# A change to a kernel

A Trainium2 kernel in raw Bass. Each change is traced through the code before it is run; then its result is given, and at the end why.

## The inputs

From the reference program:

~~~python
kernel_name = 'mk_seq_preln_d1_jaxref_r8_92be91'
_drawn_inputs = setup_inputs
def setup_inputs(seed: int=0):
    np.random.seed(seed)
    _w = jnp.asarray
    def _L0_attn_setup():
        import jax, jax.numpy as jnp
        import numpy as np
        B, L, D = (2, 256, 256)
        H, HK = (32, 8)
        HD = D // H
        W = 128
        key = jax.random.key(seed)
        ks = jax.random.split(key, 5)
        s = 1.0 / np.sqrt(D).astype(np.float32)
        return {'x': jax.random.normal(ks[0], (B, L, D), jnp.float32), 'wq': jax.random.normal(ks[1], (D, D), jnp.float32) * s, 'wk': jax.random.normal(ks[2], (D, HK * HD), jnp.float32) * s, 'wv': jax.random.normal(ks[3], (D, HK * HD), jnp.float32) * s, 'wo': jax.random.normal(ks[4], (D, D), jnp.float32) * s}
    _L0_attn_in = _L0_attn_setup()
    def _L0_ffn_setup():
        import jax, jax.numpy as jnp
        import numpy as np
        E, TOPK, H, I, NSH = (8, 2, 256, 640, 2)
        B, S = (2, 128)
        key = jax.random.key(seed)
        ks = jax.random.split(key, 8)
        sc = 0.02
        return {'x': jax.random.normal(ks[0], (B, S, H), dtype=jnp.float32), 'w_router': jax.random.normal(ks[1], (E, H), dtype=jnp.float32), 'wg': jax.random.normal(ks[2], (E, I, H), dtype=jnp.float32) * sc, 'wu': jax.random.normal(ks[3], (E, I, H), dtype=jnp.float32) * sc, 'wd': jax.random.normal(ks[4], (E, H, I), dtype=jnp.float32) * sc, 'sg': jax.random.normal(ks[5], (NSH, I, H), dtype=jnp.float32) * sc, 'su': jax.random.normal(ks[6], (NSH, I, H), dtype=jnp.float32) * sc, 'sd': jax.random.normal(ks[7], (NSH, H, I), dtype=jnp.float32) * sc}
    _L0_ffn_in = _L0_ffn_setup()
    _d = {'L0_attn_x': _L0_attn_in['x'], 'L0_attn_wq': _L0_attn_in['wq'], 'L0_attn_wk': _L0_attn_in['wk'], 'L0_attn_wv': _L0_attn_in['wv'], 'L0_attn_wo': _L0_attn_in['wo'], 'L0_ffn_w_router': _L0_ffn_in['w_router'], 'L0_ffn_wg': _L0_ffn_in['wg'], 'L0_ffn_wu': _L0_ffn_in['wu'], 'L0_ffn_wd': _L0_ffn_in['wd'], 'L0_ffn_sg': _L0_ffn_in['sg'], 'L0_ffn_su': _L0_ffn_in['su'], 'L0_ffn_sd': _L0_ffn_in['sd']}
    _x0 = _d['L0_attn_x']
    _d['L0_attn_x'] = jax.random.normal(jax.random.fold_in(jax.random.key(seed), 1), (2, 1024, 256), dtype=_x0.dtype)
    del _x0
    return _d
def setup_inputs(seed=0):
    import zlib
    import numpy as np
    out = dict(_drawn_inputs(seed))
    spreads = {}
    factors = {'L0_ffn_w_router': 3.41, 'L0_ffn_wg': 2.991, 'L0_ffn_wu': 2.963, 'L0_ffn_wd': 2.961}
    for name, (base, spread) in spreads.items():
        noise = np.random.default_rng([zlib.crc32(name.encode()), seed]).standard_normal(out[name].shape)
        drawn = base * np.exp(spread * noise) if base else spread * noise
        out[name] = jnp.asarray(drawn.astype(out[name].dtype))
    for name, factor in factors.items():
        out[name] = (out[name] * factor).astype(out[name].dtype)
    return out
~~~

## The kernel

This version passes the check below. Parts that the changes do not touch are left out, as marked.

~~~python
from contextlib import ExitStack
import numpy as np
import concourse.bass as bass
from concourse import mybir
P = 128
B, L, D = 2, 1024, 256
T = B * L
NT = T // P
H, KV, HD = 32, 8, 8
REP = H // KV
BAND = 128
E, TOPK, I, NSH = 8, 2, 640, 2
KD = D // P
KI = I // P
NC = 4
CT = T // NC
# ... lines 17 to 22 left out
BOUNDED = 40.0
ROUNDING = 1.02
TWO_ONES = 1.0 + 0x3F80 / 2.0 ** 23
PARTS = 3
# ... lines 27 to 31 left out
HALF = P // 2
assert PAIR_ROWS + FIRST_PART <= HALF
# ... lines 34 to 36 left out
assert KI * D == BW
# ... lines 38 to 50 left out
FIRST = 1
# ... lines 52 to 73 left out
def exponentials():
    plain = iter([(PLAIN, a, kt) for a in range(QP) for kt in plain_of(a)])
    special = {j: (kind, a, None) for kind, where in ((MIXED, MIXED_AT), (MERGED, MERGED_AT)) for a, j in enumerate(where)}
    return [special[j] if j in special else next(plain) for j in range(len(special) + sum(len(plain_of(a)) for a in range(QP)))]
EXPS = exponentials()
# ... lines 79 to 94 left out
def issue_order():
    order = [e for products, _ in TURNS for e in products if isinstance(e, int)]
# ... lines 97 to 99 left out
ISSUE = issue_order()
ISSUE_NO = {e: i for i, e in enumerate(ISSUE)}
def buffers():
    buf = {}
    for i, e in enumerate(ISSUE):
# ... lines 105 to 133 left out
def value_order():
    order = [v for back in range(2) for _, values in TURNS for v in values if len(v) == 2 + back]
    order = [unit(*v[0:2]) for v in order]
    assert sorted(order) == list(range(UNITS))
    return {k: i for i, k in enumerate(order)}
# ... lines 139 to 142 left out
NMERGE = 2 * QP
def masks_before(k):
    a, kt = UNIT[k]
    m = 3 + 4 * (a - 1)
    if kt in plain_of(a):
        return None
    if a == 0:
        return {source_of(0): 2, own_of(0): 3}[k]
    return {below_of(a): m + 2, source_of(a): m + 3, own_of(a): m + 4}[k]
STEPS = NSH * KI
XT_BANK = (4, 6, 6, 6)
FIRST_O = (6, 2 * BUF[NEXP - 3])
TURN = {1: -1, 2: 6, 3: 13}
def turned(step, after):
# ... lines 157 to 162 stand in the diff
    k_scr = nc.dram_tensor("k_scr", [PARTS, NG * HD, L], BF16).ap()
    shift_scr = nc.dram_tensor("shift_scr", [NG, SHIFT_ROWS, REP * KT, P], BF16).ap()
    w_scr = nc.dram_tensor("w_scr", [E * BLOCKS, P, 2, BW], F32).ap()
    o_scr = nc.dram_tensor("o_scr", [QC, NG, REP, 2 * HD, CT], F32).ap()
    xn_scr = nc.dram_tensor("xn_scr", [T + P, D], F32).ap()
    ctx = ExitStack()
    with ctx:
        def sb(name, shape, dt=F32):
            return ctx.enter_context(nc.sbuf_tensor(name, shape, dt))[tuple(slice(None) for _ in shape)]
        def sem(name):
            return ctx.enter_context(nc.semaphore(name))
        xres = sb("xres", [P, NT, D])
        ident = sb("ident", [P, P])
        stats = sb("stats", [P, TPC, 6])
# ... lines 177 to 191 left out
        column = sb("column", [P, P])
# ... lines 193 to 206 left out
        before = sb("before", [P, P], BF16)
# ... lines 208 to 215 left out
        def at(name, shape, dt, word):
            return nc.alloc_sbuf_tensor_at(name, shape, dt, offset=start + 4 * word)[tuple(slice(None) for _ in shape)]
# ... lines 218 to 224 left out
        parts = at("parts", [P, 2, 3, PARTS, CT], BF16, 0)
# ... lines 226 to 278 left out
        kst = carve(2 * L // 2).bitcast(BF16).rearrange("p (s k) -> p s k", s=2)
# ... lines 280 to 284 left out
        norm_row = carve(6)
# ... lines 286 to 295 left out
        hidT = x2_words[:, 4 * D:4 * D + 2 * 2 * I].rearrange("p (s w k t) -> p s w k t", s=2, w=2, k=KI)
# ... lines 297 to 300 left out
        ps = ctx.enter_context(nc.psum_tensor("ps", [P, 8, 512], F32))[:, :, :]
# ... lines 302 to 321 left out
        c_xlo, s_hi, s_split, e_xlo, e_hThi, r_pos, r_pos_hot, r_place = (sem(n) for n in (
            "c_xlo", "s_hi", "s_split", "e_xlo", "e_hThi", "r_pos", "r_pos_hot", "r_place"))
        s_gu, s_act, s_hid, s_down, s_out = (sem(n) for n in ("s_gu", "s_act", "s_hid", "s_down", "s_out"))
        e_in = [sem("e_in0"), sem("e_in1")]
        e_tx, e_xT, e_gu, e_act, e_hid, e_th, e_hT, e_mm, e_y = (sem(n) for n in (
            "e_tx", "e_xT", "e_gu", "e_act", "e_hid", "e_th", "e_hT", "e_mm", "e_y"))
# ... lines 328 to 331 left out
        shift_low, shift_high = sem("shift_low"), sem("shift_high")
# ... lines 333 to 337 left out
        a_sq, a_norm, u_norm, u_top, u_root, u_row, u_flag = (sem(n) for n in (
            "a_sq", "a_norm", "u_norm", "u_top", "u_root", "u_row", "u_flag"))
        u_shift, u_step, a_normax = sem("u_shift"), sem("u_step"), sem("a_normax")
# ... lines 341 to 353 left out
        def layernorm(eng, src, dst, base, n0, xn_done, round_, sums=True):
# ... lines 355 to 369 left out
            for t in range(TPC):
                last = nc.vector.tensor_scalar(dst(t), src(t), meanvar[:, t, 0:1], rstd[:, t:t + 1],
                                               ALU.subtract, ALU.mult)
# ... lines 373 to 391 left out
        def store_parts(eng, c):
            b, qc = divmod(c, QC)
            for m in range(3):
# ... lines 395 to 397 left out
                eng.dma_start(rows.rearrange("a r t -> r a t"), parts[0:r, qc, m, :, :]).then_inc(qk_stored[qc], 16)
        @block.sync
        def _(sp):
# ... lines 401 to 404 left out
            for one in (*qk_stored, m_scores, shift_stored, *o_stored, c_proj, c_kept, m_shift, s_hid, s_out, e_xT,
                        e_hid, e_hT, e_y, e_xlo, e_mm, *w_stored, a_vsb, a_normax, c_lsb):
# ... lines 407 to 424 left out
            def load_stack(n, s):
                for half in range(2):
                    x0, r0 = half * (REP // 2 * L), half * HALF + FIRST_PART
                    for r, m in enumerate(PARTNERS):
# ... lines 429 to 431 left out
                        sp.dma_start(kst[r0:r0 + m * HD, s, :],
# ... lines 433 to 446 left out
            def load_shift(n, s, landed):
                for half in range(2):
                    r0, n0 = half * HALF + 1, half * (REP // 2 * KT)
# ... lines 450 to 567 left out
        def _(pool):
# ... lines 569 to 578 left out
            for p, rows in enumerate((xn_scr, out)):
                pool.dma_start(rows[T:T + P, :], zero).then_inc(e_added[p], 16)
            step(nc.gpsimd.memset(headsum[:, :, :], 1.0))
            for w, rows in enumerate((REP * HD, HD)):
# ... lines 583 to 599 left out
            nc.gpsimd.iota(column[:, :], [[1, P]], base=0, channel_multiplier=0,
# ... lines 601 to 607 left out
            nc.gpsimd.iota(prio[:, :, :], [[0, NT], [-1, E]], base=E, channel_multiplier=0,
                           allow_small_or_imprecise_dtypes=True).then_inc(const, 1)
            pool.wait_ge(a_xn, 2)
            step(nc.gpsimd.memset(vaug[:, :, :, :], 0.0))
            nc.gpsimd.memset(vaug[:, :, :, HD:2 * HD], 1.0).then_inc(vaug_ready, 1)
            pool.wait_ge(vaug_ready, 1)
            nc.gpsimd.memset(kst[:, :, :].bitcast(F32), TWO_ONES).then_inc(const, 1)
            pool.wait_ge(qst_zero, 1)
            pool.wait_ge(const, N_CONST)
            for half in range(2):
                pool.dma_start(qst[half * HALF:half * HALF + 1, :, :, :], kst[8 + 2 * half:10 + 2 * half, :, :]) \
                    .then_inc(qst_ones, 16)
            pool.wait_ge(a_xn, NC)
            for side, own in enumerate((True, False)):
                step(nc.gpsimd.memset(keep[:, side, :], 1.0))
# ... lines 623 to 629 stand in the diff
                                         base=(KT - 1) * P, pattern=[[-1, wide]], channel_multiplier=1))
            nc.gpsimd.affine_select(out=bandmask[:, :], in_=bandmask[:, :], compare_op=ALU.is_ge, fill=0.0,
                                    base=BAND - (KT - 1) * P, pattern=[[1, wide]], channel_multiplier=-1) \
                .then_inc(band_ready, 1)
            def keep_part(dst, src, own):
                nc.gpsimd.affine_select(
                    out=dst, in_=src, compare_op=ALU.is_ge if own else ALU.is_gt, fill=0.0, base=0,
                    pattern=[[0, REP], [-1 if own else 1, P]], channel_multiplier=1 if own else -1).then_inc(masked, 1)
            def exp_done(n, e):
                wait_apart(pool, s_free, n * NEXP + (BUFS + e + 1))
            def mask_pair(n, a):
                left, right = slice(0, P), slice(P, QW)
                both, own = prob[:, SLOT[source_of(a)]], prob[:, SLOT[own_of(a)]]
                exp_done(n, MERGED_AT[a])
# ... lines 644 to 700 left out
        def _(act):
# ... lines 702 to 705 left out
            def xT1_out(c):
                act.wait_ge(a_tp, c + 1)
                for k in range(KD if c else 1):
                    nc.scalar.copy(x1T[:, c % 2, k, :], ps[:, k, :]).then_inc(a_xT, 1)
            def first_parts(c, between):
# ... lines 711 to 713 left out
                def first(m):
                    act.wait_ge(a_proj, c * 3 + m + 1)
                    nc.scalar.copy(parts[0:rows(m), qc, m, 0, :], ps[0:rows(m), 2 + m, :]).then_inc(a_p0, 1)
                    if m == 2:
                        between()
                    act.wait_ge(a_p0, c * 3 + m + 1)
                    nc.scalar.activation(squares[0:rows(m), qc, m, :], parts[0:rows(m), qc, m, 0, :], ACT.Square) \
                        .then_inc(a_sq, 1)
                def second(m):
                    act.wait_ge(a_rem, c * 3 + m + 1)
                    nc.scalar.copy(parts[0:rows(m), qc, m, 1, :], rem[0:rows(m), qc, m, :]).then_inc(a_p1, 1)
# ... lines 725 to 733 left out
            def values_out(c):
# ... lines 735 to 737 left out
                nc.scalar.copy(vaug[:, b * KV:(b + 1) * KV, qc * TPC:(qc + 1) * TPC, 0:HD],
                               ps[:, 5, 0:TPC * KV * HD].rearrange("p (t g d) -> p g t d", t=TPC, g=KV)).then_inc(a_vsb, 1)
            act.dma_start(xres[:, TPC // 2:TPC, :], x[TPC // 2 * P:TPC * P, :].rearrange("(t p) d -> p t d", p=P)) \
                .then_inc(x_in[0], 16)
            for dst, w in ((wq_sb, wq), (wk_sb, wk), (wv_sb, wv), (wo_sb, wo), (wr_sb, wr)):
                act.dma_start(dst, w.rearrange("(k p) n -> p k n", p=P)).then_inc(wq_in if w is wq else w_in, 16)
            root(1)
            xT1_out(0)
            root(2)
            for c in range(NC):
                first_parts(c, (lambda: xT1_out(c + 1)) if c + 1 < NC else (lambda: None))
                if c + 2 < NC:
                    root(c + 3)
                values_out(c)
            act.wait_ge(u_top, 1)
            nc.scalar.activation(norm_row[0:1, 3:4], norm_row[0:1, 2:3], ACT.Sqrt).then_inc(u_root, 1)
            act.wait_ge(const, N_CONST)
# ... lines 755 to 761 stand in the diff
                first = (SLOT[k0] * REP * 2 + side0) * P
                apart_by = (SLOT[k1] * REP * 2 + side1) * P - first
                flat = prob.rearrange("p c h q -> p (c h q)")[:, first:first + 2 * apart_by]
                return flat.rearrange("p (s x) -> p s x", s=2)[:, :, 0:REP * QW] \
                    .rearrange("p s (h y) -> p h s y", y=QW)[:, :, :, 0:P]
            act.sem_inc(p_free, UNITS)
            for n in range(NG):
                for e, (kind, a, kt) in enumerate(EXPS):
                    for k in slots_written(e):
                        back, v = tenant_before(k)
                        act.wait_ge(p_free, n * UNITS + (UNITS * (1 - back) + VALUE_NO[v] + 1))
                    if kind == MERGED:
                        act.wait_ge(merged, n * NMERGE + (2 * a + 2))
                    else:
# ... lines 776 to 791 left out
            def x2_out(c):
                act.wait_ge(c_tp, c + 1)
                for k in range(KD):
                    nc.scalar.copy(x2T[:, 0, k, ds(c * CT, CT)], ps[:, XT_BANK[c] + k, :]).then_inc(c_xT, 1)
                act.dma_start(xn_scr[ds(c * CT, CT), :].rearrange("(t p) d -> p t d", p=P), xnc if c else xnc_first) \
                    .then_inc(c_kept, 16)
            def shared(c):
                for q in range(STEPS):
# ... lines 800 to 804 left out
                    nc.scalar.copy(hsh[:, q % HR, 0, :], hsf[:, q % 2, :]).then_inc(s_hi, 1)
# ... lines 806 to 816 left out
            def xT_out(j, p):
                act.wait_ge(e_tx, j + 1)
                nc.scalar.copy(xsT[:, p, 0], ps[:, 7, 0:D].rearrange("p (k t) -> p k t", k=KD)).then_inc(e_xT, 1)
            def hT_out(j, p):
                act.wait_ge(e_th, j + 1)
                nc.scalar.copy(hidT[:, p, 0].rearrange("p k t -> p (k t)"),
                               ps[:, 4:6, :].rearrange("p b n -> p (b n)")[:, 0:I]).then_inc(e_hThi, 1)
            def gate(j, p):
                act.wait_ge(e_gu, j + 1)
                nc.scalar.activation(gact[:, p, :], ps[:, 0:3, :].rearrange("p b n -> p (b n)")[:, 0:I], ACT.Silu) \
                    .then_inc(e_act, 1)
            xT_out(0, 0)
            xT_out(1, 1)
            gate(0, 0)
            def pair(i):
                for p in range(2):
                    j = i * 2 + p
                    hT_out(j, p)
                    gate(j + 1, 1 - p)
                    xT_out(j + 2, p)
            act.wait_ge(r_tiles, 5)
# ... lines 838 to 844 stand in the diff
            dve.sem_inc(a_p1, 3)
            dve.sem_inc(acc_free, 2)
            dve.sem_inc(y_free, 1)
            nc.vector.memset(squares[KV * HD:P, :, 2, :], 0.0).then_inc(first_const, 1)
            nc.vector.memset(qst[:, :, :, :].bitcast(F32), 0.0).then_inc(qst_zero, 1)
            def rows_of(c, t):
                return xres[:, c * TPC + t, :]
            def row_stats(c, tiles):
                if 0 in tiles:
                    dve.wait_ge(x_in[c], 16 if c else 32)
                for t in tiles:
                    nc.vector.bn_stats(stats[:, t, :], rows_of(c, t)).then_inc(dve_step, 1)
            def row_variances(c):
                for t in range(TPC):
                    wait_apart(dve, dve_step, c * A_LN + t + 1)
# ... lines 860 to 862 left out
            def rows_out(c):
# ... lines 864 to 866 left out
                for t in range(TPC):
                    nc.vector.tensor_scalar(xn1[:, c % 2, t, :], rows_of(c, t), meanvar[:, t, 0:1], rstd[:, t:t + 1],
                                            ALU.subtract, ALU.mult).then_inc(a_xn if t == TPC - 1 else dve_step, 1)
            def last_parts(c, ahead):
                qc = c % QC
                rows = lambda m: P if m < 2 else KV * HD
                def left_over(m):
                    r = rows(m)
                    dve.wait_ge(a_p0, c * 3 + m + 1)
                    nc.vector.tensor_tensor(rem[0:r, qc, m, :], ps[0:r, 2 + m, :], parts[0:r, qc, m, 0, :],
                                            ALU.subtract).then_inc(a_rem, 1)
# ... lines 878 to 881 left out
                def third(m):
                    r = rows(m)
                    dve.wait_ge(a_p1, c * 3 + (m + 1 + 3))
                    nc.vector.tensor_tensor(parts[0:r, qc, m, 2, :], rem[0:r, qc, m, :], parts[0:r, qc, m, 1, :],
                                            ALU.subtract).then_inc(a_p2, 1)
# ... lines 887 to 909 left out
            dve.wait_ge(a_tp, 1)
            nc.vector.tensor_copy(x1T[:, 0, 1, :], ps[:, 1, :]).then_inc(a_xT, 1)
            row_stats(1, range(TPC))
            row_variances(1)
            rows_out(1)
            for c in range(NC):
                last_parts(c, c + 2 < NC)
            dve.wait_ge(a_p2, NC * 3)
            dve.wait_ge(const, N_CONST)
            dve.wait_ge(u_row, 1)
            nc.vector.reduce_max(norm_row[0:1, 0:1], ps[0:1, 7, 0:64], AX)
            nc.vector.reduce_max(norm_row[0:1, 1:2], ps[0:1, 7, 64:96], AX).then_inc(u_step, 1)
            dve.wait_ge(u_step, 1)
            nc.vector.tensor_tensor(norm_row[0:1, 2:3], norm_row[0:1, 0:1], norm_row[0:1, 1:2], ALU.mult) \
                .then_inc(u_step, 1)
# ... lines 925 to 940 stand in the diff
                dve.wait_ge(band_ready, 1)
                with dve.Fori(0, NG) as g:
                    for q in range(REP * KT):
                        wait_apart(dve, m_scores, g * (REP * KT) + (q + 1) + FIRST)
                        w0 = (KT - 1 - q % KT) * P
                        nc.vector.tensor_tensor_reduce(
                            out=maxjunk[:, q % 2, :], in0=ps[:, 2 * (q % 2):2 * (q % 2) + 2, :].rearrange("p b n -> p (b n)"),
                            in1=bandmask[:, w0:w0 + L], scale=1.0, scalar=-3.0e38, op0=ALU.add, op1=ALU.max,
                            accum_out=rowmax[:, q:q + 1]).then_inc(m_free, 1)
                    dve.wait_ge(m_t, g + 1)
                    dve.wait_ge(shift_stored, g * 16 + (32 + FIRST))
                    nc.vector.tensor_scalar(shift[0:REP * KT, 0, :], ps[0:REP * KT, 7, 0:P], -1.0, None, ALU.mult) \
                        .then_inc(m_step, 1)
                    dve.wait_ge(m_step, g + 1)
                    nc.vector.scalar_tensor_tensor(out=shift[0:REP * KT, 1, :], in0=ps[0:REP * KT, 7, 0:P], scalar=-1.0,
                                                   in1=shift[0:REP * KT, 0, :], op0=ALU.mult, op1=ALU.subtract) \
# ... lines 957 to 964 left out
            def merge_pair(g, a):
                sides = slice(0 if a else 1, 2)
                for bank in range(2):
                    if bank == 0:
                        wait_apart(dve, s_ready, g * NEXP + (ISSUE_NO[MERGED_AT[a]] + 1))
                    wait_apart(dve, x_ready, g * NMERGE + (2 * a + bank + 1))
                    into = ps[:, 2 * BUF[MERGED_AT[a]] + bank, :].rearrange("p (h s q) -> p h s q", h=2, s=2)[:, :, sides, :]
# ... lines 972 to 974 left out
            def split(n, p, into, stored):
# ... lines 976 to 980 left out
                nc.vector.tensor_tensor(lo, raw[:, p, :], hi.bitcast(F32), ALU.subtract).then_inc(w_split, 1)
# ... lines 982 to 1050 left out
            def xT_copy(c):
# ... lines 1052 to 1054 left out
                nc.vector.tensor_tensor(x2T[:, 1, :, ds(c * CT, CT)], turned_rows,
                                        x2T[:, 0, :, ds(c * CT, CT)].bitcast(F32), ALU.subtract).then_inc(c_xlo, 1)
# ... lines 1057 to 1064 left out
                    for c in turned(step, i):
                        invert(c, i)
                for c in turned(step, 3):
                    normalize(c)
                for c in turned(step, 5):
                    new_rows(c)
                for c in turned(step, 7):
                    xT_copy(c)
                if step == 0:
                    logits_out(0)
                for c in turned(step, 9):
                    logits_out(c)
            def shared(c, between):
                for q in range(STEPS):
                    step = c * STEPS + q
# ... lines 1080 to 1096 stand in the diff
            merge_pair(NG - 1, 2)
            acc_out(NG - 1, 0)
            merge_pair(NG - 1, 3)
            add_first(0)
            add_first(1)
            first_rows()
            acc_out(NG - 1, 1)
            xT_copy(0)
            ahead_of(-1)
            base += NC * C_DVE - TPC
            count = [base]
            def link(ins):
                count[0] += 1
                ins.then_inc(dve_step, 1)
                dve.wait_ge(dve_step, count[0])
# ... lines 1112 to 1132 left out
            def weigh():
# ... lines 1134 to 1137 left out
                for k, w in enumerate((w1, w2)):
                    link(nc.vector.tensor_copy(w_parts[:, k, 0, :], w))
                    link(nc.vector.tensor_tensor(w_parts[:, k, 1, :], w, w_parts[:, k, 0, :].bitcast(F32), ALU.subtract))
# ... lines 1141 to 1153 left out
            def count_rows_last():
                scan_rows(0, (4, 8))
                link(nc.vector.tensor_tensor(pre, scan[0], total, ALU.subtract))
# ... lines 1157 to 1163 left out
            def count_tiles_last():
# ... lines 1165 to 1171 left out
                link(nc.vector.tensor_tensor(first_slot, ends, ntile, ALU.subtract))
                link(nc.vector.tensor_scalar(first_slot, first_slot, float(P), None, ALU.mult))
            def place():
                rank = ps[:, 6, 0:NT * E].rearrange("p (t e) -> p t e", t=NT)
                link(nc.vector.tensor_tensor(pre, pre, first_slot.unsqueeze(1).to_broadcast([P, NT, E]), ALU.add))
                nc.vector.tensor_tensor(pre, pre, rank, ALU.add).then_inc(r_place, 1)
                dve.wait_ge(r_place, 1)
                for slot, one in ((slot0, first), (slot1, second)):
                    link(nc.vector.tensor_tensor(eq, pre, one, ALU.mult))
                    link(nc.vector.reduce_sum(slot, eq, AX))
            def tiles_first():
                link(nc.vector.tensor_tensor(cmp, ends.unsqueeze(1).to_broadcast([P, NTILE, E]),
                                             steps[:, :].unsqueeze(2).to_broadcast([P, NTILE, E]), ALU.is_le))
                link(nc.vector.reduce_sum(tile_ef[:, :], cmp, AX))
                link(nc.vector.tensor_tensor(tile_first[:, 1:], tile_ef[:, 1:], tile_ef[:, 0:NTILE - 1], ALU.not_equal))
                nc.vector.scalar_tensor_tensor(out=tile_after[:, :], in0=tile_first[:, :], scalar=16.0, in1=adds_before[:, :],
                                               op0=ALU.mult, op1=ALU.add).then_inc(r_tiles, 1)
                link(nc.vector.tensor_scalar(tile_ef[:, :], tile_ef[:, :], float(E - 1), None, ALU.min))
                nc.vector.tensor_scalar(tile_need[:, :], tile_ef[:, :], 1.0, None, ALU.add).then_inc(r_tiles, 1)
                nc.vector.tensor_copy(tile_end[:, :], ends).then_inc(r_tiles, 1)
                link(nc.vector.tensor_scalar(slot_f[:, :], steps[:, :], 2.0, ends[:, E - 1:E], ALU.mult, ALU.is_lt))
                link(nc.vector.reduce_sum(pair_f, slot_f[:, :], AX))
                nc.vector.tensor_scalar(last_pairs[:, :], pair_f, -2.0, None, ALU.add).then_inc(r_tiles, 1)
# ... lines 1195 to 1202 left out
            def slot_rows(k):
                slot, tile_no, hot = (slot0, slot1)[k], wsum, tile_hot[k]
                over_tiles = lambda v, n: v.unsqueeze(2).to_broadcast([P, NT, n])
                link(nc.vector.tensor_copy(slot_no[:, :], slot))
                link(nc.vector.tensor_scalar(slot_no[:, :], slot_no[:, :], P.bit_length() - 1, None, ALU.arith_shift_right))
                link(nc.vector.tensor_copy(tile_no, slot_no[:, :]))
                nc.vector.scalar_tensor_tensor(out=slot, in0=tile_no, scalar=-float(P), in1=slot, op0=ALU.mult, op1=ALU.add) \
# ... lines 1210 to 1220 left out
            def place_rows(k):
                dve.wait_ge(r_pos, k + 1)
                nc.vector.tensor_tensor(pos_hot[k], column[:, :].unsqueeze(1).unsqueeze(1).to_broadcast([P, NT // TPC, TPC, P]),
# ... lines 1224 to 1226 left out
            def slot_table():
                dve.wait_ge(r_table, TOPK)
                link(nc.vector.tensor_copy(slot_w[:, :], ps[:, 6, NTILE:2 * NTILE]))
                link(nc.vector.tensor_tensor(slot_w[:, :], slot_w[:, :], ps[:, 6, 2 * NTILE:3 * NTILE], ALU.add))
                link(nc.vector.tensor_scalar(slot_f[:, :], ps[:, 6, 0:NTILE], 0.0, None, ALU.is_equal))
                link(nc.vector.tensor_tensor(slot_f[:, :], slot_f[:, :], row_no[:, :], ALU.mult))
                link(nc.vector.tensor_tensor(slot_f[:, :], slot_f[:, :], ps[:, 6, 0:NTILE], ALU.add))
                nc.vector.tensor_scalar(slot_to[:, :], slot_f[:, :], float(T), None, ALU.add).then_inc(r_index, 1)
                nc.vector.tensor_scalar(slot_from[:, :], ps[:, 6, 0:NTILE], float(T), None, ALU.add).then_inc(r_index, 1)
            def routing(step):
                if step == 24:
                    score_all()
                    select_first()
                if step == 25:
                    select_second()
                if step == 26:
                    weigh()
                if step == 27:
                    count_rows_first()
                    count_rows_last()
# ... lines 1247 to 1254 stand in the diff
                    slot_rows(0)
                    tiles_last()
                if step == 32:
                    slot_values(0)
                if step == 33:
                    place_rows(0)
                if step == 34:
                    slot_rows(1)
                if step == 35:
# ... lines 1264 to 1271 stand in the diff
                                        ps[:, 0:3, :].rearrange("p b n -> p (b n)")[:, I:2 * I], ALU.mult) \
                    .then_inc(e_hid, 1)
            def xT_low(j, p):
                dve.wait_ge(e_xT, j + 1 + FIRST)
                nc.vector.tensor_tensor(xsT[:, p, 1], ps[:, 7, 0:D].rearrange("p (k t) -> p k t", k=KD),
                                        xsT[:, p, 0].bitcast(F32), ALU.subtract).then_inc(e_xlo, 1)
            def hT_low(j, p):
                dve.wait_ge(e_hThi, j + 1)
                nc.vector.tensor_tensor(hidT[:, p, 1].rearrange("p k t -> p (k t)"),
                                        ps[:, 4:6, :].rearrange("p b n -> p (b n)")[:, 0:I],
                                        hidT[:, p, 0].rearrange("p k t -> p (k t)").bitcast(F32), ALU.subtract) \
                    .then_inc(e_hT, 1)
            def y_out(j, p):
                dve.wait_ge(e_mm, j + 1 + FIRST)
                wait_apart(dve, y_free, j + 1)
                nc.vector.tensor_scalar(ysb[:, p, :], ps[:, 6, 0:D], slot_w[:, ds(j, 1)], None, ALU.mult).then_inc(e_y, 1)
            for c in range(NC):
                shared(c, routing)
            xT_low(1, 1)
            up(0, 0)
            def routed_pair(i):
                for p in range(2):
                    j = i * 2 + p
                    hT_low(j, p)
                    xT_low(j + 2, p)
                    up(j + 1, 1 - p)
                    y_out(j, p)
            j = for_pairs(dve, 1, routed_pair) * 2 + 2
# ... lines 1300 to 1306 stand in the diff
            def transpose_x(c):
                pe.wait_ge(a_xn, c + 1)
                for k in range(KD):
                    for t in range(TPC):
                        last = nc.tensor.transpose(ps[:, k, t * P:(t + 1) * P], xn1[:, c % 2, t, k * P:(k + 1) * P],
                                                   ident[:, :])
                last.then_inc(a_tp, 1)
            def idle_turns(bank, n):
                for _ in range(n):
                    nc.tensor.transpose(ps[:, bank, 0:P], ident[:, :], ident[:, :])
            pe.wait_ge(ident_ready, 1)
            idle_turns(7, 30)
            transpose_x(0)
            idle_turns(7, 4)
            pe.wait_ge(first_const, N_FIRST)
# ... lines 1322 to 1347 left out
                        last = nc.tensor.matmul(ps[32 * m:32 * m + 32, 6, :], headsum[:, m // 2, :],
                                                squares[:, c % QC, m, :], start=True, stop=True)
                    last.then_inc(a_norm, 1)
                if c < NC - 1:
                    value_rows(range(TPC)).then_inc(a_v, 1)
                    squared_norms()
                else:
                    value_rows(range(TPC // 2))
                    squared_norms()
                    value_rows(range(TPC // 2, TPC)).then_inc(a_v, 1)
            pe.wait_ge(u_norm, 1)
            nc.tensor.transpose(ps[0:1, 7, 0:96], norm[0:96, :], ident[0:96, 0:96]).then_inc(u_row, 1)
            pe.wait_ge(u_flag, 2)
            pe.wait_ge(ones_ready, 1)
            nc.tensor.matmul(ps[:, 7, 128:129], ones_row[0:1, :], norm_row[0:1, 5:6], start=True, stop=True) \
# ... lines 1363 to 1370 stand in the diff
                        for qt in range(KT):
                            q = h * KT + qt
                            pe.wait_ge(m_free, n * (REP * KT) + (q + 1))
                            for half in range(2):
                                last = nc.tensor.matmul(ps[:, 2 * (q % 2) + half, :], gqst[0:ROWS, h, qt * P:(qt + 1) * P],
                                                        gkst[0:ROWS, half * 512:(half + 1) * 512], start=True, stop=True)
                            last.then_inc(m_scores, 1)
                    pe.wait_ge(m_free, n * (REP * KT) + (REP * KT + 2))
                    pe.wait_ge(m_shift, n + FIRST)
                    nc.tensor.transpose(ps[0:REP * KT, 7, 0:P], rowmax[:, :], ident[:, :]).then_inc(m_t, 1)
                pe.wait_ge(m_shift, NG + FIRST)
                pe.wait_ge(shift_in, 64)
            def score(s, bank, half, place, qt, tiles, kt):
                r0 = half * HALF
                return nc.tensor.matmul(
                    ps[:, bank, :].rearrange("p (h q) -> p h q", h=2)[:, :, place * P:(place + tiles) * P],
                    kst[r0:r0 + HALF, s, kt * P:(kt + 1) * P], qst[r0:r0 + HALF, s, :, qt * P:(qt + tiles) * P],
# ... lines 1388 to 1444 left out
            def turn_of(n, s, turn, t, before, after):
                products_of(n, s, turn, t, after)
                values_of(n, s, turn, t, before)
            def group(n, s, turn):
                for t in range(1, len(TURNS)):
                    turn_of(n, s, turn, t, True, True)
                turn_of(n + 1, 1 - s, turn + s, 0, True, True)
            pe.wait_ge(qst_ones, 32)
            for i in range(AHEAD):
                kind, _, kt = EXPS[ISSUE[i]]
                assert kind == PLAIN
                pe.wait_ge(shift_low, 1 if kt < KT // 2 else 2)
                pe.wait_ge(shift_high, 1 if kt < KT // 2 else 2)
                scores(0, 0, 0, i)
# ... lines 1459 to 1466 stand in the diff
            group(NG - 2, 0, NG // 2 - 1)
            def project(c, tiles):
                for t in tiles:
                    bank = 6 + t // 2 if c else FIRST_O[t // 2]
                    for k in range(KD):
                        last = nc.tensor.matmul(ps[:, bank, t % 2 * D:(t % 2 + 1) * D],
                                                numer[:, k, t * P:(t + 1) * P], wo_sb[:, k, :],
                                                start=(k == 0), stop=(k == KD - 1))
                    if t % 2:
                        last.then_inc(c_proj, 1)
            LAST_MERGE = max(t for t, (products, _) in enumerate(TURNS) if (QP - 1, 1) in products)
            last = (NG - 1, 1, NG // 2 - 1)
            for t in range(1, LAST_MERGE + 2):
                turn_of(*last, t, True, False)
# ... lines 1481 to 1524 left out
            def shared_up(c, q):
                pe.wait_ge(s_hid, c * STEPS + max(q - 1, 0) + FIRST)
                for half in range(2):
                    o = half * I + (q % KI) * P
                    for w, v in UP_PRODUCTS:
                        if q == 0 and half == 0 and v:
                            pe.wait_ge(c_xlo, c + 1)
                        for k in range(KD):
                            last = nc.tensor.matmul(ps[:, 2 * (q % 2) + half, :], wr_all[:, q // KI, k, w, o:o + P],
# ... lines 1534 to 1536 left out
            def shared_down(c, q):
# ... lines 1538 to 1540 left out
                o = (q % KI) * D
                for t in range(TPC):
                    for w, v in PRODUCTS:
                        last = nc.tensor.matmul(ps[:, 4 + t // 2, t % 2 * D:(t % 2 + 1) * D],
                                                hsh[:, q % HR, v, t * P:(t + 1) * P], wr_all[:, q // KI, 2, w, o:o + D],
# ... lines 1546 to 1557 left out
                last.then_inc(e_tx, 1)
            PIECES = [(n0, min(512, 2 * I - n0)) for n0 in range(0, 2 * I, 512)]
            def slot_tile(j):
                return pe.value_load(tile_slot[0:1, ds(j, 1)], min_val=0, max_val=WSLOTS - 1)
            def routed_up_first(j, p, slot, later=True):
                pe.wait_ge(e_xlo, j + 1 + FIRST)
                if later:
                    pe.wait_ge(e_act, j)
                routed_up(p, slot, PIECES[0:1])
            def routed_up(p, slot, pieces):
                for n0, n in pieces:
                    for k in range(KD):
                        for w, v in PRODUCTS:
                            last = nc.tensor.matmul(ps[:, n0 // 512, 0:n], xsT[:, p, v, k, :],
                                                    wr_all[:, ds(slot, 1), k, w, n0:n0 + n].rearrange("p o n -> p (o n)"),
# ... lines 1573 to 1589 stand in the diff
                                                start=(k == 0 and w + v == 0),
                                                stop=(k == KI - 1 and (w, v) == PRODUCTS[-1]))
                last.then_inc(e_mm, 1)
            def routed_rest(j, p, slot_next, half_next, between=lambda: None):
                routed_hT(j, p)
                slot_next = slot_next()
                routed_up(1 - p, slot_next, PIECES[1:2])
                loaded = between()
                routed_up(1 - p, slot_next, PIECES[2:]).then_inc(e_gu, 1)
                if half_next is not None:
                    routed_xT(j + 2, p, half_next)
                return slot_next, loaded
            def shared(c):
                pe.wait_ge(c_xT, (c + 1) * KD)
                for q in range(STEPS):
# ... lines 1605 to 1615 left out
                    if step in TABLE_STEPS:
                        slot_products(TABLE_STEPS.index(step))
# ... lines 1618 to 1631 left out
                shared(c)
            slot = slot_tile(0)
            routed_up_first(0, 0, slot, later=False)
            routed_up(0, slot, PIECES[1:]).then_inc(e_gu, 1)
            routed_up_first(1, 1, slot_tile(1))
            def pair_of_tiles(i):
                j = i * 2
                slot_1, (slot_0, slot_2) = routed_rest(j, 0, lambda: slot_tile(j + 1), i + 1,
                                                       lambda: (slot_tile(j), slot_tile(j + 2)))
                routed_down(j, 0, slot_0)
                routed_up_first(j + 2, 0, slot_2)
                _, slot_3 = routed_rest(j + 1, 1, lambda: slot_2, i + 1, lambda: slot_tile(j + 3))
                routed_down(j + 1, 1, slot_1)
                routed_up_first(j + 3, 1, slot_3)
            pe.wait_ge(s_out, NC * TPC + FIRST)
# ... lines 1647 to 1654 stand in the diff
    from concourse.bass_utils import run_bass_kernel_spmd
    def expert_layout(gate, up, down):
        n = gate.shape[0]
        g = gate.transpose(0, 2, 1).reshape(n, KD, P, 1, I)
        u = up.transpose(0, 2, 1).reshape(n, KD, P, 1, I)
        gu = np.concatenate([g, u], axis=3).reshape(n, KD, P, BW)
        d = down.transpose(0, 2, 1).reshape(n, KI, P, D).transpose(0, 2, 1, 3).reshape(n, 1, P, BW)
        return np.concatenate([gu, d], axis=1).reshape(n * BLOCKS, P, BW)
    a = {k[3:]: np.asarray(v) for k, v in inputs.items()}
    arrays = {
        "x": a["attn_x"].reshape(T, D),
        "wq": a["attn_wq"].reshape(D, KV, REP, HD).transpose(0, 1, 3, 2).reshape(D, D),
         "wk": a["attn_wk"], "wv": a["attn_wv"], "wo": a["attn_wo"],
        "w_router": a["ffn_w_router"].T,
# ... lines 1669 to 1678 left out
~~~

## The check

Each version is built for the chip and then run in the instruction-level simulator with its race detector on. The run must end, and the outputs must be finite and agree with the reference within bounds. A version can fail by a data race, a semaphore race, a deadlock, NaN or inf, wrong values, a read of memory that it has not written, or a refusal by the build. The simulator fills memory that was never written with NaN and refuses most reads of bytes that still belong to an earlier tile.

## Change 1, to the kernel above

~~~diff
--- before.py
+++ after.py
@@ -157,6 +157,7 @@
     return [c for c, x in TURN.items() if step == x + after]
 EXP_STEP, RANK_STEP, TABLE_STEPS = 23, 27, (36, 37)
 HOT = 3
+LAST_PARTS = ((0, 2), (2, KI))
 CONST_ROW = ((0, 0, L // 2), (0, L // 2, L), (1, 0, L))
 def build(nc, x, wq, wk, wv, wo, wr, wexp, wsh, out):
     q_scr = nc.dram_tensor("q_scr", [PARTS, NG, HD, REP * L], BF16).ap()
@@ -623,7 +624,7 @@
                 nc.gpsimd.affine_select(out=keep[:, side, :], in_=keep[:, side, :], compare_op=ALU.is_ge if own else ALU.is_gt, fill=0.0,
                                         base=0, pattern=[[-1 if own else 1, P]], channel_multiplier=1 if own else -1) \
                     .then_inc(keep_ready, 1)
-            pool.wait_ge(shift_low, 3)
+            pool.wait_ge(shift_low, 4)
             wide = (2 * KT - 1) * P
             step(nc.gpsimd.memset(bandmask[:, :], MASKED))
             step(nc.gpsimd.affine_select(out=bandmask[:, :], in_=bandmask[:, :], compare_op=ALU.is_gt, fill=0.0,
@@ -755,7 +756,7 @@
             act.wait_ge(ones_ready, 1)
             nc.scalar.activation(exp_of_one[0:1, :], ones_row[0:1, 0:1], ACT.Exp)
             act.wait_ge(u_shift, 1)
-            for s, k0, k1 in CONST_ROW:
+            for s, k0, k1 in CONST_ROW[0:2]:
                 nc.scalar.copy(kst[HALF:HALF + 1, s, k0:k1], ps[HALF:HALF + 1, 7, 128:129].to_broadcast([1, k1 - k0])) \
                     .then_inc(shift_high, 1)
             def probs_of(k0, side0, k1, side1):
@@ -838,7 +839,10 @@
             j = for_pairs(act, 1, pair) * 2 + 2
             hT_out(j, 0)
             gate(j + 1, 1)
-            hT_out(j + 1, 1)
+            act.wait_ge(e_th, j + 2)
+            for i, (k0, k1) in enumerate(LAST_PARTS):
+                nc.scalar.copy(hidT[:, 1, 0, k0:k1].rearrange("p k t -> p (k t)"), ps[:, 4 + i, 0:(k1 - k0) * P]) \
+                    .then_inc(e_hThi, 1)
         @block.vector
         def _(dve):
             dve.sem_inc(m_free, 2)
@@ -925,16 +929,19 @@
             dve.wait_ge(u_step, 2)
             nc.vector.tensor_scalar(norm_row[0:1, 2:3], norm_row[0:1, 2:3], SCALE * SCALE * ROUNDING, 1e30,
                                     ALU.mult, ALU.min).then_inc(u_top, 1)
-            dve.wait_ge(u_root, 1)
-            nc.vector.tensor_scalar(norm_row[0:1, 4:5], norm_row[0:1, 3:4], BOUNDED, None, ALU.is_le).then_inc(u_step, 1)
+            dve.wait_ge(u_top, 1)
+            nc.vector.tensor_scalar(norm_row[0:1, 4:5], norm_row[0:1, 2:3], BOUNDED * BOUNDED, None, ALU.is_le).then_inc(u_step, 1)
             dve.wait_ge(u_step, 3)
             nc.vector.tensor_scalar(flag[0:1, :], norm_row[0:1, 4:5], -1.0, 1.0, ALU.mult, ALU.add).then_inc(u_flag, 1)
+            dve.wait_ge(u_root, 1)
             nc.vector.scalar_tensor_tensor(out=norm_row[0:1, 5:6], in0=norm_row[0:1, 3:4], scalar=-1.0 / SCALE,
                                            in1=norm_row[0:1, 4:5], op0=ALU.mult, op1=ALU.mult).then_inc(u_flag, 1)
             dve.wait_ge(u_shift, 1)
             for s, k0, k1 in CONST_ROW:
                 nc.vector.tensor_copy(kst[0:1, s, k0:k1], ps[0:1, 7, 128:129].to_broadcast([1, k1 - k0])) \
                     .then_inc(shift_low, 1)
+            dve.wait_ge(shift_high, 2)
+            nc.vector.tensor_copy(kst[HALF:HALF + 1, 1, :], kst[HALF:HALF + 1, 0, :]).then_inc(shift_low, 1)
             base = NC * A_DVE
             dve.wait_ge(u_flag, 2)
             with dve.If(dve.value_load(flag[0:1, 0:1], min_val=0, max_val=1) > 0):
@@ -1080,17 +1087,21 @@
                     dve.wait_ge(s_act, step + 1)
                     nc.vector.tensor_tensor(hsf[:, q % 2, :], gsh[:, q % 2, :], ps[:, 2 * (q % 2) + 1, :], ALU.mult) \
                         .then_inc(s_hid, 1)
+                    between(step)
                     dve.wait_ge(s_hi, step + 1)
                     nc.vector.tensor_tensor(hsh[:, q % HR, 1, :], hsf[:, q % 2, :], hsh[:, q % HR, 0, :].bitcast(F32),
                                             ALU.subtract).then_inc(s_split, 1)
                     ahead_of(step)
-                    between(step)
+                    if step == TABLE_STEPS[-1]:
+                        slot_table()
                 if c == NC - 1:
                     xT_low(0, 0)
                 dve.wait_ge(s_down, c + 1)
                 for t in range(TPC):
                     nc.vector.tensor_tensor(x_rows(c, t), x_rows(c, t), ps[:, 4 + t // 2, t % 2 * D:(t % 2 + 1) * D],
                                             ALU.add).then_inc(s_out, 1)
+                if c == NC - 2:
+                    tiles_first()
             merge_pair(NG - 1, 1)
             invert(0, INVERT - 1)
             normalize(0)
@@ -1247,8 +1258,6 @@
                 if step == 28:
                     count_tiles_first()
                     count_tiles_last()
-                if step == 29:
-                    tiles_first()
                 if step == 30:
                     place()
                 if step == 31:
@@ -1264,8 +1273,6 @@
                     slot_values(1)
                 if step == 36:
                     place_rows(1)
-                if step == 37:
-                    slot_table()
             def up(j, p):
                 dve.wait_ge(e_act, j + 1)
                 nc.vector.tensor_tensor(hid[:, p, :], gact[:, p, :],
@@ -1300,7 +1307,12 @@
             hT_low(j, 0)
             up(j + 1, 1)
             y_out(j, 0)
-            hT_low(j + 1, 1)
+            for i, (k0, k1) in enumerate(LAST_PARTS):
+                dve.wait_ge(e_hThi, j + 2 + i)
+                nc.vector.tensor_tensor(hidT[:, 1, 1, k0:k1].rearrange("p k t -> p (k t)"),
+                                        ps[:, 4 + i, 0:(k1 - k0) * P],
+                                        hidT[:, 1, 0, k0:k1].rearrange("p k t -> p (k t)").bitcast(F32), ALU.subtract) \
+                    .then_inc(e_hT, 1)
             y_out(j + 1, 1)
         @block.tensor
         def _(pe):
@@ -1363,8 +1375,8 @@
                 .then_inc(u_shift, 1)
             pe.wait_ge(a_p2, NC * 3)
             with pe.If(pe.value_load(flag[0:1, 0:1], min_val=0, max_val=1) > 0):
-                pe.wait_ge(shift_low, 3)
-                pe.wait_ge(shift_high, 3)
+                pe.wait_ge(shift_low, 4)
+                pe.wait_ge(shift_high, 2)
                 with pe.Fori(0, NG) as n:
                     pe.wait_ge(m_in, n * STACK_IN + STACK_IN)
                     for h in range(REP):
@@ -1459,8 +1471,7 @@
             pe.wait_ge(shift_low, 2)
             pe.wait_ge(shift_high, 2)
             turn_of(0, 0, 0, 0, False, True)
-            pe.wait_ge(shift_low, 3)
-            pe.wait_ge(shift_high, 3)
+            pe.wait_ge(shift_low, 4)
             with pe.Fori(0, NG // 2 - 1) as it:
                 group(it * 2, 0, it)
                 group(it * 2 + 1, 1, it)
@@ -1573,17 +1584,20 @@
                                                     start=(k == 0 and w + v == 0),
                                                     stop=(k == KD - 1 and (w, v) == PRODUCTS[-1]))
                 return last
-            def routed_hT(j, p):
+            def routed_hT(j, p, place=lambda k: (4 + k // 4, k % 4)):
                 pe.wait_ge(e_hid, j + 1 + FIRST)
                 pe.wait_ge(e_hT, j + FIRST)
                 for k in range(KI):
-                    last = nc.tensor.transpose(ps[:, 4 + k // 4, k % 4 * P:(k % 4 + 1) * P],
+                    bank, column = place(k)
+                    last = nc.tensor.transpose(ps[:, bank, column * P:(column + 1) * P],
                                                hid[:, p, k * P:(k + 1) * P], ident[:, :])
                 last.then_inc(e_th, 1)
-            def routed_down(j, p, slot):
-                pe.wait_ge(e_hT, j + 1 + FIRST)
+            def routed_down(j, p, slot, parts=((0, KI),)):
                 pe.wait_ge(e_y, j + FIRST)
+                starts = {k0: i for i, (k0, _) in enumerate(parts)}
                 for k in range(KI):
+                    if k in starts:
+                        pe.wait_ge(e_hT, j + (starts[k] + 1 + FIRST))
                     for w, v in PRODUCTS:
                         last = nc.tensor.matmul(ps[:, 6, 0:D], hidT[:, p, v, k, :],
                                                 wr_all[:, ds(slot, 1), 2, w, k * D:(k + 1) * D].rearrange("p o n -> p (o n)"),
@@ -1647,8 +1661,8 @@
             j = for_pairs(pe, 1, pair_of_tiles, True) * 2 + 2
             slot_1, slot_0 = routed_rest(j, 0, lambda: slot_tile(j + 1), None, lambda: slot_tile(j))
             routed_down(j, 0, slot_0)
-            routed_hT(j + 1, 1)
-            routed_down(j + 1, 1, slot_1)
+            routed_hT(j + 1, 1, lambda k: (4, k) if k < LAST_PARTS[1][0] else (5, k - LAST_PARTS[1][0]))
+            routed_down(j + 1, 1, slot_1, LAST_PARTS)
 _OUT = ((B, L, D), "float32")
 def kernel(**inputs):
     import concourse.bacc as bacc
~~~

### Trace

1. The hunks in diff order:
- `LAST_PARTS = ((0, 2), (2, KI))`, with KI = 5.
- Pool waits `shift_low` 4 instead of 3.
- ScalarE does only `CONST_ROW[0:2]`, so `shift_high` ends at 2.
- ScalarE's last `hT_out` becomes two copies, banks 4 and 5, two `e_hThi`.
- VectorE compares `norm_row[2:3]` with BOUNDED² after `u_top`, takes `u_root` later, and adds a copy of `kst[HALF,1,:]` with a fourth `shift_low`.
- `between(step)` moves ahead of the `s_hi` wait. `slot_table()` stays after `ahead_of`. `tiles_first()` moves from step 29 to the end of chunk 2.
- VectorE's last `hT_low` becomes two parts.
- PE waits `shift_low` 4 and `shift_high` 2.
- `routed_hT` gains `place`, `routed_down` gains `parts`, and the last tile uses both.

2. Norm chain. `u_step` counts are 1 (second `reduce_max`), 2 (product), 3 (`is_le`). The new `is_le` reads column 2, written by the instruction that increments `u_top`; `dve.wait_ge(u_top, 1)` covers this same-engine read. ScalarE's Sqrt also reads column 2 and writes column 3, so nothing overlaps the write to column 4. The product into column 5 reads column 3 after `u_root` 1 and column 4 after `u_step` 3. The test v <= 1600 matches sqrt(v) <= 40 for nonnegative v, apart from rounding at the edge; the clamp at 1e30 still gives false. `u_flag` still reaches 2, flag first, column 5 second, and PE waits for 2.

3. Constant rows. ScalarE writes `kst[64, 0, 0:512]` and `[512:1024]`, so `shift_high` = 2. VectorE writes row 0 in three copies, waits `shift_high` 2, and copies 1024 bf16 values from `kst[64,0,:]` to `kst[64,1,:]`. That is one SBUF input, with input and output both starting at partition 64: legal. The values are the rounded bf16 of the same PSUM word, so the copy equals the old result. Is the memset of `kst` ordered before it? VectorE has passed `dve.wait_ge(const, N_CONST)`, and that memset increments `const`. Do stack loads touch row 64? They start at `half * HALF + FIRST_PART`; FIRST_PART's value is left out, but rows 0 and 64 hold the constants, and the loads' relation to row 64 is what it was.

4. Could any engine read `kst[64,1,:]` early? The scores of the AHEAD loop and `turn_of(0, 0, 0, 0, ...)` use s = 0, under `shift_low` 2 and `shift_high` 2. The first s = 1 comes from `group`, behind `pe.wait_ge(shift_low, 4)`. The fourth increment follows the third on the same queue and follows `shift_high` 2, so 4 covers all rows. The If branch waits 4 and 2. No printed wait still asks `shift_high` for 3; the omitted lines cannot be checked.

5. Is there a cycle? Pool waits `shift_low` 4, which needs `shift_high` 2. That needs ScalarE past `const`, `ones_ready` and `u_shift`. Pool increments `const` before its own wait, and PE's `u_shift` needs `u_flag` 2. Sqrt needs only `u_top`. None of these needs the bandmask, so the chain ends. Bank 7 column 128 is read by VectorE in quadrant 0 and ScalarE in quadrant 2, and reads in different quadrants of a bank do not collide, as the Trainium skill's PSUM page says. One ScalarE read has gone and none was added.

6. Shared loop. STEPS = 10, so chunk 2 holds steps 20..29. The last `ahead_of` work is `logits_out(3)` at 13 + 9 = 22, and routing starts at 24, so the `dve_step` counts of `ahead_of` and `link` keep their order. `link` counts at trace time: 28's tile counts, then `tiles_first` after chunk 2's additions, then `place` at 30. That is the former order of the links. The additions increment only `s_out`, so no count shifts.

7. Does routing, now ahead of the split, wait for PE work that needs that split? `slot_table` waits `r_table` TOPK, whose second product is at PE step 37; it stays after split 37. `place_rows(1)` at 36 precedes it. The rank product belongs to PE step 27 and is read in `place` at step 30, when splits through 29 are done. Where `count_tiles_first` at 28 needs that product, split 27 is done too. `place_rows(k)` waits `r_pos`; the printed part of `slot_rows` is VectorE work in an earlier step. The waits of `score_all`, `slot_values` and `count_rows_first` are in omitted lines and cannot be traced.

8. Did routing rely on the `s_hi` wait? Before `between(30)`, VectorE has `s_act` 31, which follows PE's up products of step 30, issued after rank at 27; the read of bank 6 stays ordered. For the exponential of step 23, `s_act` 25 is a later ScalarE instruction than step 23's, and ScalarE is a strict FIFO. The exact place in ScalarE's loop is left out. Consumers of routing results see them earlier, never later, except those of `tiles_first`.

9. `tiles_first` later: it waits behind `s_down` 3. Is that dependent on `r_tiles`? The printed `r_tiles` wait is ScalarE's 5 before the pair loop; shared down products need `s_split`, whose split 29 precedes it. The five increments all come from VectorE, in the former order. Both helper functions are defined before `shared(c, routing)` runs, so the names resolve.

10. Last tile, number j+1. PE waits `e_hid` j+2+FIRST and `e_hT` j+1+FIRST, so VectorE has finished reading banks 4 and 5 for tile j. Transposes k = 0, 1 go to bank 4 columns 0..255, k = 2, 3, 4 to bank 5 columns 0..383; 384 fits 512. `e_th` becomes j+2. ScalarE copies bank 4 (256 columns), then bank 5 (384 columns): `e_hThi` j+2, then j+3. VectorE waits `j + 2 + i`, the same numbers. While VectorE reads bank 4, ScalarE reads bank 5; VectorE reads bank 5 after j+3. No collision.

11. `e_hT` after tile j is j+1+FIRST; the parts bring j+2+FIRST and j+3+FIRST. `routed_down(j + 1, 1, ...)` waits (j+1)+(0+1+FIRST) at k = 0 and (j+1)+(1+1+FIRST) at k = 2. Both match and both increments are reached. In the loop, `starts` is {0: 0}, giving the old j+1+FIRST. `e_y` moving first matters little: it asks for the preceding `y_out`, which needs only `e_mm` of the preceding tile, already issued. The accumulation in bank 6 keeps its start and stop flags across the middle wait, with no other matmul between.

12. `hidT[:, 1]` overwrite: its former PE readers are tile j-1's down matmuls, issued before the transposes behind `e_th`; matmuls complete in order. The merged `k t` slices are contiguous, and operand dtypes match the old ones.

13. Weighing: no printed line yields a fault. The riskiest new access is the read of `kst[64,1,:]` by the s = 1 scores, closed by `pe.wait_ge(shift_low, 4)`. The remaining doubt is routing ahead of the `s_hi` wait, where some waits are not printed. The forecast is that the version passes.

Verdict before the run: it passes the check (chance of passing: 86 in 100).

### Result

The version passed the check. It also gave the right result on a Trainium2 chip.

## Why change 1 passed

A near version failed with a data race:

~~~text
PsumBankConflict: PSUM bank conflict (core 0): DVE READ(ps) and the earlier Activation READ(ps) both use PSUM bank 4, partitions 0-31, and nothing orders them: the earlier instruction is Activation instruction #731 and engine DVE is only synchronized with Activation instructions through #730.
Prior Instruction I-3384 : ACT TensorCopy out=[dt.float32r@x2T_51_set+2560:[[8192, 128], [1, 384]]] in=[dt.float32@ps_set+2304:[[4096, 128], [1, 384]]]  update:S[e_hThi]++1
[cut]
~~~

From that version to this one:

~~~diff
--- before.py
+++ after.py
@@ -841,7 +841,7 @@
             gate(j + 1, 1)
             act.wait_ge(e_th, j + 2)
-            for k0, k1 in LAST_PARTS:
-                nc.scalar.copy(hidT[:, 1, 0, k0:k1].rearrange("p k t -> p (k t)"),
-                               ps[:, 4:6, :].rearrange("p b n -> p (b n)")[:, k0 * P:k1 * P]).then_inc(e_hThi, 1)
+            for i, (k0, k1) in enumerate(LAST_PARTS):
+                nc.scalar.copy(hidT[:, 1, 0, k0:k1].rearrange("p k t -> p (k t)"), ps[:, 4 + i, 0:(k1 - k0) * P]) \
+                    .then_inc(e_hThi, 1)
         @block.vector
         def _(dve):
@@ -1311,5 +1311,5 @@
                 dve.wait_ge(e_hThi, j + 2 + i)
                 nc.vector.tensor_tensor(hidT[:, 1, 1, k0:k1].rearrange("p k t -> p (k t)"),
-                                        ps[:, 4:6, :].rearrange("p b n -> p (b n)")[:, k0 * P:k1 * P],
+                                        ps[:, 4 + i, 0:(k1 - k0) * P],
                                         hidT[:, 1, 0, k0:k1].rearrange("p k t -> p (k t)").bitcast(F32), ALU.subtract) \
                     .then_inc(e_hT, 1)
@@ -1585,9 +1585,10 @@
                                                     stop=(k == KD - 1 and (w, v) == PRODUCTS[-1]))
                 return last
-            def routed_hT(j, p):
+            def routed_hT(j, p, place=lambda k: (4 + k // 4, k % 4)):
                 pe.wait_ge(e_hid, j + 1 + FIRST)
                 pe.wait_ge(e_hT, j + FIRST)
                 for k in range(KI):
-                    last = nc.tensor.transpose(ps[:, 4 + k // 4, k % 4 * P:(k % 4 + 1) * P],
+                    bank, column = place(k)
+                    last = nc.tensor.transpose(ps[:, bank, column * P:(column + 1) * P],
                                                hid[:, p, k * P:(k + 1) * P], ident[:, :])
                 last.then_inc(e_th, 1)
@@ -1661,5 +1662,5 @@
             slot_1, slot_0 = routed_rest(j, 0, lambda: slot_tile(j + 1), None, lambda: slot_tile(j))
             routed_down(j, 0, slot_0)
-            routed_hT(j + 1, 1)
+            routed_hT(j + 1, 1, lambda k: (4, k) if k < LAST_PARTS[1][0] else (5, k - LAST_PARTS[1][0]))
             routed_down(j + 1, 1, slot_1, LAST_PARTS)
 _OUT = ((B, L, D), "float32")
~~~

The place most easily broken is the last tile's hidden transpose, now drained in two parts so that ScalarE and VectorE overlap. VectorE starts part 0 at `e_hThi` j+2, while ScalarE may still be reading part 1.

In the near version both engines read the flattened `ps[:, 4:6, :]` at `k0 * P:k1 * P`. Part 1 was columns 256 to 639, so its first 256 columns lay in bank 4. The message shows this: `ps_set+2304` is 4·512 + 256, with 384 elements. VectorE was synchronized only through Activation #730, and #731 was that second copy. The reader named is DVE in bank 4; its instruction is cut off, so that it is the part 0 subtraction is likely.

Here `lambda k: (4, k) if k < LAST_PARTS[1][0] else (5, k - LAST_PARTS[1][0])` sends k = 0, 1 to bank 4 and k = 2, 3, 4 to bank 5, and both readers use `ps[:, 4 + i, 0:(k1 - k0) * P]`. VectorE reads bank 5 only at j+3.

The deciding rule is in the message and in the Trainium skill's PSUM page: two engines may not use one bank and quadrant at once, even for two reads in disjoint columns. The near version on a chip: not run.

The trace in hindsight. The forecast was right. Step 10 decided it: 256 columns in bank 4, 384 in bank 5, and `e_hThi` j+2 then j+3, which recounts correctly. Step 13 nevertheless named the `kst[64,1,:]` read as riskiest; the near run points at the bank split instead. Two side statements are inexact by the printed code. Step 11 says the preceding `y_out` "needs only `e_mm`", but `y_out` also has `wait_apart(dve, y_free, j + 1)` and follows `up` in VectorE's order. Step 4 puts the AHEAD scores under `shift_low` 2 and `shift_high` 2, but those with `kt < KT // 2` wait for 1 of each, which covers the half row they read. Neither changes the outcome. Step 9's "The five increments all come from VectorE" rests partly on left-out lines: `tiles_first` prints four `r_tiles` increments. Steps 7 and 8 also rest on unprinted waits and on ScalarE's unprinted place for the exponential; the pass settles those for the simulator, and the chip run gave the right result.

To carry over. When a PSUM drain shared by ScalarE and VectorE is split so that one engine starts after the first part, work out the bank of every part's first and last column: parts that can overlap in time must share no bank within a quadrant, even if both engines only read.
